# Transformer layer: causal attention with paired queries, norms, shared and routed MLP

A Trainium2 kernel in raw Bass, and a series of changes to it. Each change is traced through the code, then its result is given.

The kernel runs one layer over eight batches as a software pipeline: iteration i does attention for batch i, the MLP units of batch i - 1 and the closing norm of batch i - 2. The sync queue moves data by DMA, the tensor engine does matmuls and transposes, and the scalar engine does exponentials, tanh and the high halves of split operands. The vector engine does maxima, gating, bank evacuation and norms, and Pool does causal masks, low halves and norm scales. Scores live in four PSUM banks, probabilities in 18 slots of `prob`, and MLP units in a ring of three `h_full` slots that feed `h_hi` and `h_lo`. Counting semaphores order everything, and most waits name a batch base plus the position of a unit.

## The inputs

The reference program's inputs, by name, type and shape:

~~~text
L0_attn_x: float32 [8, 256, 256]
L0_attn_Wq1: float32 [256, 256]
L0_attn_Wq2: float32 [256, 256]
L0_attn_Wk: float32 [256, 256]
L0_attn_Wv: float32 [256, 256]
L0_attn_Wlam: float32 [256, 16]
L0_attn_Wo: float32 [256, 256]
L0_ffn_router_weight: float32 [8, 256]
L0_ffn_sh_gate: float32 [1024, 256]
L0_ffn_sh_up: float32 [1024, 256]
L0_ffn_sh_down: float32 [256, 1024]
L0_ffn_r_gate: float32 [128, 256]
L0_ffn_r_up: float32 [128, 256]
L0_ffn_r_down: float32 [256, 128]
~~~

## The kernel

This version passes the check below. Parts that the changes do not touch are left out, as marked.

~~~python
from contextlib import ExitStack
import concourse.bass as bass
from concourse import mybir
P = 128
B, T, D = 8, 256, 256
HEADS = 16
HEAD_DIM = D // HEADS
QHEADS = 2 * HEADS
INTER, MOE_INTER, ROUTED = 1024, 128, 8
TT = T // P
DK = D // P
FF_UNITS = (INTER + MOE_INTER) // P
SHARED_UNITS = INTER // P
QK_BLOCKS = 3 * D // P
Q_BLOCKS = 2 * D // P
QK_JOBS = QK_BLOCKS // 2
Q_JOBS = Q_BLOCKS // 2
BLOCK_HEADS = P // HEAD_DIM
PROJ_COLS = 4 * D + HEADS
PARITIES = 2
ROW_GROUP = 32
ROW_GROUPS = P // ROW_GROUP
MAX_ROWS = HEADS * (T // (P // 2))
GROUPS = 8
CONSTS = 6
ROUTER_STEPS = 5
LN_STEPS = 2 * TT
NORM1_STEPS = LN_STEPS
SCALE_STEPS = 4
SCALE_ROUND, SCALE_UNIT = 3, 2
LAST_STEPS = 3
V_COLS = 32
RING = 3
STACKS = 2
X_SLOTS = 3
HALF = P // 2
Q_TILES = T // HALF
KEY_BLOCKS = D // P
QUADS = ((0, 0, 2), (1, 0, 2), (2, 0, 1), (2, 1, 2), (3, 0, 1), (3, 1, 2))
S_UNITS = len(QUADS) * ROW_GROUPS
HEAD_GROUPS = HEADS // ROW_GROUPS
T_UNITS = 6 * HEAD_GROUPS
T_ROUNDS = ((0, 0), (0, 4), (0, 8), (1, 0), (1, 4), (1, 8))
T_ORDER = tuple((w, first + j) for w, first in T_ROUNDS for j in range(ROW_GROUPS))
CORNERS = 8
PROB_AT = (tuple(range(12)), (12, 13, 14, 15, 0, 1, 2, 3, 16, 17, 4, 5))
PROB_BLOCKS = 18
CAUSAL_ORDER = tuple((w, u) for w, u in T_ORDER if u >= CORNERS or u % 2)
DOWN_CHUNKS = 4
QK_AT = (1, 3, 5)
X1T_AT, ROUTER_AT, LOGIT_AT = 2, 3, 5
SHARED_AT, ROUTED_AT = (0, 1, 2, 4), 4
FF_FIRST, FF_MAX, FF_Y0, FF_Y1 = 0, range(1, 3), 7, 8
FF_ROUNDS = {0: 3, 1: 4, 2: 5, 5: 6}
H_ROUNDS = {0: 2, 1: 3, 2: 4, 3: 5}
PV_ROUNDS = {3: (0, 1), 4: (2, 3), 5: (4, 5, 6, 7)}
PROJ_CHUNKS = QK_JOBS + 1
W_PROJ = PROJ_CHUNKS
W_OUT = W_PROJ + 1
W_ROUTER = W_OUT + 1
SCALE = float(HEAD_DIM) ** -0.5
NEG = -3.0e38
EPS = 1e-5
F32 = mybir.dt.float32
F32R = mybir.dt.float32r
BF16 = mybir.dt.bfloat16
ALU = mybir.AluOpType
ACT = mybir.ActivationFunctionType
AX_X = mybir.AxisListType.X
AX_XY = mybir.AxisListType.XY
def build_layer(nc, x, xT, w_proj, w_out, w_gu, w_down, w_router, out):
    with ExitStack() as ctx:
        def sb(name, shape, dt=F32):
            return ctx.enter_context(nc.sbuf_tensor(name, shape, dt))
        def sem(name):
            return ctx.enter_context(nc.semaphore(name))
# ... lines 77 to 119 left out
        GU_PIECES = tuple((k, prob_flat[:, (k + 1) * slot_cols:(k + 1) * slot_cols + gu_cols]) for k in range(DK))
        DOWN_PIECES = ((slice(0, RING), mlp_out[:, 0:RING, :]), (slice(RING, 2 * RING), gate_t[:, :, :]),
                       (slice(2 * RING, FF_UNITS), h_full[:, :, :]))
        W_GATE_UP = len(GU_PIECES)
        W_DOWN = W_GATE_UP + len(DOWN_PIECES)
        def proj_chunk(c):
            return slice(c * 2 * P, (c + 1) * 2 * P if c < QK_JOBS else PROJ_COLS)
        ring = [ctx.enter_context(nc.psum_tensor(f"ring{k}", [P, 512], F32)) for k in range(RING)]
        ybank = [ctx.enter_context(nc.psum_tensor(f"ybank{k}", [P, 512], F32)) for k in range(2)]
        misc = ctx.enter_context(nc.psum_tensor("misc", [P, 512], F32))
        ff = [ctx.enter_context(nc.psum_tensor(f"ff{k}", [P, 512], F32)) for k in range(2)]
# ... lines 131 to 159 left out
        ATTN_STEPS = 1 + 3 * TT + NORM1_STEPS
        def is_first(b):
            return b == 0
        def spot(n):
            group, row = divmod(n, ROW_GROUPS)
            block, x = divmod(group, PARITIES)
            return slice(row * ROW_GROUP, (row + 1) * ROW_GROUP), x, block
        def psum_order(ap):
            return ap.rearrange("p (h i t) -> p h i t", h=2, i=Q_TILES)
        def query_order(ap):
            return ap.rearrange("p (i h t) -> p h i t", h=2, i=Q_TILES)
        def s_tile(u):
            i, first, end = QUADS[u // ROW_GROUPS]
            return i, u % ROW_GROUPS, range(first, end), (i + 1) * HALF
        def causal_count(b, w, u):
            return b * len(CAUSAL_ORDER) + CAUSAL_ORDER.index((w, u)) + 1
        def prob_of(w, u):
            return prob[:, PROB_AT[w][u], :]
        def exp_count(b, w, u):
            return b * T_UNITS + T_ORDER.index((w, u)) + 1
        def qk_bank(b, n):
            return (ybank[0], ybank[1], misc)[n] if is_first(b) else ybank[0]
        def v_bank(b, t):
            return ff[t] if is_first(b) else ring[1 + t]
        block = ctx.enter_context(nc.Block())
        @block.sync
        def _(sp):
            def load_xt(b):
                if not is_first(b):
                    sp.wait_ge(xt_hi_done, b)
                    sp.wait_ge(xt_lo_done, b)
                sp.dma_start(xt_raw[:, :, :], xT[b].rearrange("(k p) t -> p k t", p=P)).then_inc(xt_loaded, 16)
            def load_max(b):
                sp.wait_ge(max_copied, b + 1)
                for x in range(PARITIES):
                    first = (1 - x) * HEAD_DIM
                    rows = slice(first, first + (ROW_GROUPS - 1) * ROW_GROUP + 1, ROW_GROUP)
                    half = slice(x * (MAX_ROWS // 2), (x + 1) * (MAX_ROWS // 2))
                    sp.dma_start(q_rows[b % STACKS][rows, x, :, :], max_rows[half, :]).then_inc(max_loaded, 16)
            def load_x(b):
                if b > 0:
                    sp.wait_ge(x_loaded, b * 16)
                if b >= X_SLOTS:
                    sp.wait_ge(out_stored, (b - X_SLOTS + 1) * 16)
                elif b > 0:
                    sp.wait_ge(w_lo_done, W_ROUTER)
                sp.dma_start(xz[b % X_SLOTS][:, :, :], x[b].rearrange("(t p) d -> p t d", p=P)).then_inc(x_loaded, 16)
            def store_out(b):
                sp.wait_ge(out_done, (b + 1) * TT)
                sp.dma_start(out[b].rearrange("(t p) d -> p t d", p=P), xz[b % X_SLOTS][:, :, :]).then_inc(out_stored, 16)
            def iteration(i, has_last=True):
                load_x(i)
                if i + 2 < B:
                    load_xt(i + 2)
                load_max(i)
                if has_last:
                    store_out(i - 2)
            load_xt(0)
            for c in range(PROJ_CHUNKS):
                cols = proj_chunk(c)
                sp.dma_start(wp_raw[:, :, cols], w_proj[:, cols].rearrange("(k p) n -> p k n", p=P)).then_inc(wp_loaded[c], 16)
            load_xt(1)
            for k, raw in GU_PIECES:
                sp.dma_start(raw, w_gu[k * P:(k + 1) * P, :]).then_inc(wg_loaded[k], 16)
            sp.dma_start(wo_raw, w_out.rearrange("(k p) n -> p k n", p=P)).then_inc(wo_loaded, 16)
            sp.wait_ge(consts_made, 1)
            sp.dma_start(wr_raw[:, :, 0:ROUTED], w_router.rearrange("(k p) n -> p k n", p=P)).then_inc(wr_loaded, 16)
            for n, (units, raw) in enumerate(DOWN_PIECES):
                sp.dma_start(raw, w_down.rearrange("(n p) d -> p n d", p=P)[:, units, :]).then_inc(wd_loaded[n], 16)
            for i in range(B):
                iteration(i, has_last=i >= 2)
            store_out(B - 2)
            for t in range(TT):
                sp.wait_ge(out_done, (B - 1) * TT + t + 1)
                sp.dma_start(out[B - 1, t * P:(t + 1) * P, :], xz[(B - 1) % X_SLOTS][:, t, :]).then_inc(out_stored, 16)
            sp.wait_ge(out_stored, 16 * (B - 1 + TT))
        @block.gpsimd
        def _(pool):
            pool.memset(xz[2][:, :, :], 0.0).then_inc(consts_made, 1)
# ... lines 239 to 255 left out
            def split_xt(b):
                pool.wait_ge(xt_hi_done, b + 1)
                pool.tensor_tensor(xt_lo[:, :, :], xt_raw[:, :, :], xt_hi[:, :, :].bitcast(F32), ALU.subtract).then_inc(xt_lo_done, 1)
            def first_scale(b):
                base = b * SCALE_STEPS
                pool.wait_ge(attn_step, (b + 1) * ATTN_STEPS)
                if not is_first(b):
                    pool.wait_ge(x1_done, b * TT)
                pool.tensor_scalar(ln_t[:, 0, 0, :], ln_mv[:, 0, :, 1], 1.0, EPS, ALU.mult, ALU.add).then_inc(norm1_scale, 1)
# ... lines 265 to 269 left out
            def second_scale(b):
                pool.wait_ge(norm2_step, (b + 1) * LN_STEPS)
                if not is_first(b):
                    pool.wait_ge(out_done, b * TT)
                pool.tensor_scalar(ln_t[:, 1, 0, :], ln_mv[:, 1, :, 1], 1.0, EPS, ALU.mult, ALU.add).then_inc(norm2_scale, 1)
                pool.wait_ge(norm2_scale, 2 * b + 1)
                pool.tensor_tensor(ln_t[:, 1, 1, :], ln_t[:, 1, 0, :], minus_half[:, :], ALU.pow).then_inc(norm2_scale, 1)
            def split_weight(n, lo, raw, hi):
                pool.wait_ge(mlp_w_hi_done, n)
                pool.tensor_tensor(lo, raw, hi.bitcast(F32), ALU.subtract).then_inc(mlp_w_lo_done, 1)
            def h_rests(b, units):
                for n in units:
                    pool.wait_ge(h_hi_done, b * FF_UNITS + n + 1)
                    pool.tensor_tensor(h_lo[:, n, :], h_full[:, n % RING, :], h_hi[:, n, :].bitcast(F32),
                                       ALU.subtract).then_inc(h_lo_done, 1)
            def causal(b, pieces):
                for w, u in pieces:
                    if u < CORNERS:
                        last = PROB_AT[w][u]
                        v = prob[:, last - 1:last + 1, 0:T].rearrange("p x (i c) -> p x i c", i=2)
                    else:
                        v = prob_of(w, u).rearrange("p (x i c) -> p x i c", x=2, i=2)
                    pool.wait_ge(exp_done, exp_count(b, w, u))
                    pool.affine_select(out=v, in_=v, compare_op=ALU.is_ge, fill=0.0, base=0,
                                       pattern=[[0, 2], [HALF, 2], [0, 2], [1, HALF]], channel_multiplier=-1).then_inc(causal_done, 1)
            def causal_round(b, k):
                w, first = T_ROUNDS[k]
                causal(b, [(w, u) for u in range(first, first + ROW_GROUPS) if (w, u) in CAUSAL_ORDER])
            def add_shared(b):
                z = xz[b % X_SLOTS]
                pool.wait_ge(shared_copied, b + 1)
                pool.tensor_tensor(z[:, :, :], z[:, :, :], shared_out, ALU.add).then_inc(z2_shared_done, 1)
            def add_routed(b):
                z = xz[b % X_SLOTS]
                pool.wait_ge(routed_copied, (b + 1) * TT)
                pool.wait_ge(z2_shared_done, b + 1)
                pool.tensor_tensor(z[:, :, :], z[:, :, :], routed_out, ALU.add).then_inc(z2_done, TT)
            def iteration(i, has_next, has_prev, has_last):
                if has_next and has_prev:
                    split_xt(i + 1)
                if has_prev:
                    first_scale(i - 1)
                if has_last:
                    add_shared(i - 2)
                    add_routed(i - 2)
                if has_prev:
                    h_rests(i - 1, range(FF_MAX[-1]))
                for k in range(len(T_ROUNDS)):
                    causal_round(i, k)
                    if has_last and k == SCALE_ROUND:
                        second_scale(i - 2)
                    if has_prev and k in H_ROUNDS:
                        h_rests(i - 1, range(H_ROUNDS[k], H_ROUNDS[k] + 1))
                if has_prev:
                    h_rests(i - 1, range(FF_Y0 - 1, FF_UNITS))
            split_xt(1)
            for k, raw in GU_PIECES:
                split_weight(k + 1, wg_lo[:, k, :], raw, wg_hi[:, k, :])
            for n, (units, raw) in enumerate(DOWN_PIECES):
                split_weight(W_GATE_UP + n + 1, wd_lo[:, units, :], raw, wd_hi[:, units, :])
            for i in range(B):
                iteration(i, i + 1 < B, i >= 1, i >= 2)
            first_scale(B - 1)
            h_rests(B - 1, range(SCALE_UNIT))
            second_scale(B - 2)
            h_rests(B - 1, range(SCALE_UNIT, FF_UNITS))
            for t in range(TT):
                one = slice(t, t + 1)
                pool.wait_ge(last_norm_step, LAST_STEPS * (t + 1))
                if t == 0:
# ... lines 340 to 342 left out
                pool.tensor_tensor(ln_t[:, 1, 1, one], ln_t[:, 1, 0, one], minus_half[:, one], ALU.pow).then_inc(last_scale, 1)
        @block.scalar
        def _(act):
            def copy(o, i):
                return nc.scalar.activation(o, i, ACT.Copy)
            def split_xt(b):
                act.wait_ge(xt_loaded, (b + 1) * 16)
                copy(xt_hi[:, :, :], xt_raw[:, :, :]).then_inc(xt_hi_done, 1)
            def query_rows(b, n):
                act.wait_ge(qk_full, b * QK_JOBS + n + 1)
                if is_first(b) and n == 0:
                    act.wait_ge(parity_made, 2 * PARITIES)
                for x in range(PARITIES):
                    act.activation(query_order(q_rows[b % STACKS][:, x, n, :]), psum_order(qk_bank(b, n)[:, :]), ACT.Copy,
                                   scale=parity[:, x:x + 1]).then_inc(q_done, 1)
            def key_rows(b):
                act.wait_ge(qk_full, (b + 1) * QK_JOBS)
                for x in range(PARITIES):
                    act.activation(k_rows[b % STACKS][:, x, :, :], qk_bank(b, QK_JOBS - 1)[:, :].rearrange("p (n t) -> p n t", n=KEY_BLOCKS),
                                   ACT.Identity, bias=other_row[:, x:x + 1], scale=parity[:, x:x + 1]).then_inc(k_done, 1)
            def values(b, t):
                act.wait_ge(v_full, b * TT + t + 1)
                copy(v_ones[:, t, :, 0:HEAD_DIM], v_bank(b, t)[:, 0:D].rearrange("p (h d) -> p h d", h=HEADS)).then_inc(v_copied, 1)
                act.activation(lam_th[:, t, :], v_bank(b, t)[:, D:D + HEADS], ACT.Tanh, scale=0.5).then_inc(v_done, 1)
            def max_copy(b):
                act.wait_ge(maxT_full, b + 1)
                if not is_first(b):
                    act.wait_ge(max_loaded, b * (16 * PARITIES))
                copy(max_rows[:, :], misc[0:MAX_ROWS, 0:P]).then_inc(max_copied, 1)
            def exps(b, k):
                w, first = T_ROUNDS[k]
                if is_first(b) and k in (1, 3):
                    act.wait_ge(mlp_w_lo_done, 1 + k // 3)
                for j in range(ROW_GROUPS):
                    act.wait_ge(t_full, exp_count(b, w, first + j))
                    if j == 0 and k >= 4:
                        act.wait_ge(pv_full, b * GROUPS + 2 * (k - 3))
                    act.activation(prob_of(w, first + j), score_banks[j][:, :], ACT.Exp, scale=SCALE).then_inc(exp_done, 1)
            def gate_tanh(b, n):
                act.wait_ge(gu_full, b * FF_UNITS + n + 1)
                if is_first(b) and n == 0:
                    act.wait_ge(mlp_w_lo_done, W_DOWN)
                if n >= RING:
                    act.wait_ge(h_done, b * FF_UNITS + n - RING + 1)
                act.activation(gate_t[:, n % RING, :], ff[n % 2][:, 0:T], ACT.Tanh, scale=0.5).then_inc(gate_th_done, 1)
            def h_first(b, n):
                act.wait_ge(h_done, b * FF_UNITS + n + 1)
                copy(h_hi[:, n, :], h_full[:, n % RING, :]).then_inc(h_hi_done, 1)
            def mlp_units(b, units):
                for n in units:
                    gate_tanh(b, n)
                    if n > 0:
                        h_first(b, n - 1)
            def yT_first(b):
                act.wait_ge(yT_full, b + 1)
                copy(yT_hi[:, :, :], ybank[1][:, :].rearrange("p (k t) -> p k t", k=DK)).then_inc(yT_hi_done, 1)
            def first_norm(b):
                act.wait_ge(norm1_scale, (b + 1) * SCALE_STEPS)
                z = xz[b % X_SLOTS]
                for t in range(TT):
                    act.activation(z[:, t, :], z[:, t, :], ACT.Identity, bias=ln_shift[:, t:t + 1],
                                   scale=ln_t[:, 0, 1, t:t + 1]).then_inc(x1_done, 1)
            def x1T_first(b, bank=ybank[1]):
                act.wait_ge(x1T_full, b + 1)
                copy(x1T_hi[:, :, :], bank[:, :].rearrange("p (k t) -> p k t", k=DK)).then_inc(x1T_hi_done, 1)
            def router(b, bank=ff[0]):
                act.wait_ge(logitT_full, b + 1)
                copy(logitT[:, :], bank[0:ROUTED, 0:T]).then_inc(logitT_done, 1)
            def router_exp(b):
                act.wait_ge(router_step, b * ROUTER_STEPS + 1)
                act.activation(comb[:, 1, :], comb[:, 0, :], ACT.Exp).then_inc(top_exp_done, 1)
            def copy_shared(b):
                act.wait_ge(shared_full, b + 1)
                if not is_first(b):
                    act.wait_ge(z2_shared_done, b)
                copy(shared_out, ff[1][:, :].rearrange("p (t d) -> p t d", t=TT)).then_inc(shared_copied, 1)
            def scale_routed(b):
                act.wait_ge(routed_full, b + 1)
                act.wait_ge(router_step, (b + 1) * ROUTER_STEPS)
                if not is_first(b):
                    act.wait_ge(z2_done, b * TT)
                for t in range(TT):
                    act.activation(routed_out[:, t, :], ff[0][:, t * D:(t + 1) * D], ACT.Copy,
                                   scale=comb[:, 5, t:t + 1]).then_inc(routed_copied, 1)
            def iteration(i, has_next, has_prev, has_last):
                if has_next and has_prev:
                    split_xt(i + 1)
                if has_prev:
                    first_norm(i - 1)
                if has_next:
                    query_rows(i + 1, 0)
                if is_first(i):
                    split_gate_up(1)
                if has_prev:
                    x1T_first(i - 1)
                    router(i - 1)
                if has_next:
                    query_rows(i + 1, 1)
                if is_first(i):
                    split_weight(wo_hi[:, :, :], wo_raw, wo_loaded)
                    split_weight(wr_hi[:, :, :], wr_raw, wr_loaded)
                    for n, (units, raw) in enumerate(DOWN_PIECES):
                        split_weight(wd_hi[:, units, :], raw, wd_loaded[n], mlp_w_hi_done)
                if has_last:
                    copy_shared(i - 2)
                    scale_routed(i - 2)
                if has_next:
                    key_rows(i + 1)
                if has_prev:
                    router_exp(i - 1)
                    mlp_units(i - 1, (FF_FIRST,))
                max_copy(i)
                if has_prev:
                    mlp_units(i - 1, FF_MAX)
                for k in range(len(T_ROUNDS)):
                    exps(i, k)
                    if has_prev and k in FF_ROUNDS:
                        gate_tanh(i - 1, FF_ROUNDS[k])
                    if has_prev and k in H_ROUNDS:
                        h_first(i - 1, H_ROUNDS[k])
                if has_next:
                    values(i + 1, 0)
                if has_prev:
                    h_first(i - 1, FF_Y0 - 1)
                    gate_tanh(i - 1, FF_Y0)
                    gate_tanh(i - 1, FF_Y1)
                    h_first(i - 1, FF_Y0)
                yT_first(i)
                if has_prev:
                    h_first(i - 1, FF_Y1)
                if has_next:
                    values(i + 1, 1)
            def split_weight(hi, raw, loaded, done=w_hi_done):
                act.wait_ge(loaded, 16)
                copy(hi, raw).then_inc(done, 1)
            def split_gate_up(n):
                k, raw = GU_PIECES[n]
                split_weight(wg_hi[:, k, :], raw, wg_loaded[k], mlp_w_hi_done)
            split_xt(0)
            for c in range(QK_JOBS):
                split_weight(wp_hi[:, :, proj_chunk(c)], wp_raw[:, :, proj_chunk(c)], wp_loaded[c])
            query_rows(0, 0)
# ... lines 485 to 496 left out
            router(B - 1, ybank[1])
            mlp_units(B - 1, range(1))
            router_exp(B - 1)
            mlp_units(B - 1, range(1, FF_UNITS))
            h_first(B - 1, FF_UNITS - 1)
        @block.tensor
        def _(pe):
            def product(o, lhs_hi, lhs_lo, rhs_hi, rhs_lo, first, last):
                pe.matmul(o, lhs_lo, rhs_hi, start=first, stop=False)
                pe.matmul(o, lhs_hi, rhs_lo, start=False, stop=False)
                return pe.matmul(o, lhs_hi, rhs_hi, start=False, stop=last)
# ... lines 508 to 526 left out
            def v_job(b, t):
                q = slice(t * P, (t + 1) * P)
                w = slice(3 * D, PROJ_COLS)
                for k in range(DK):
                    mm = product(v_bank(b, t)[:, 0:D + HEADS], xt_hi[:, k, q], xt_lo[:, k, q], wp_hi[:, k, w], wp_lo[:, k, w],
                                 k == 0, k == DK - 1)
                mm.then_inc(v_full, 1)
            def quad(b, q):
                units = range(q * ROW_GROUPS, (q + 1) * ROW_GROUPS)
                if q == 0:
                    pe.wait_ge(q_done, (b + 1) * (Q_JOBS * PARITIES))
                    pe.wait_ge(k_done, (b + 1) * PARITIES)
                    if is_first(b):
                        pe.wait_ge(consts_made, CONSTS)
                    else:
                        pe.wait_ge(v_done, (b + 1) * TT)
                for u in units:
                    if q > 0:
                        pe.wait_ge(max_done, b * S_UNITS + u - ROW_GROUPS + 1)
                    elif not is_first(b):
                        pe.wait_ge(exp_done, b * T_UNITS - ROW_GROUPS + u + 1)
                    i, row, parities, keys = s_tile(u)
                    heads = len(parities) * Q_JOBS
                    o = score_banks[row][:, 0:heads * keys].rearrange("p (h k) -> p h k", k=keys)
                    pe.matmul(o[:, :, keys - HALF:keys], ident_b[:, :], mask_b[:, :].unsqueeze(1).to_broadcast([P, heads, HALF]),
                              start=True, stop=False, skip_group_check=True)
                i, _, parities, keys = s_tile(units[0])
                tiles = [(x, block) for x in parities for block in range(Q_JOBS)]
                for j, (x, block) in enumerate(tiles):
                    for row in range(ROW_GROUPS):
                        rows = slice(row * ROW_GROUP, (row + 1) * ROW_GROUP)
                        mm = pe.matmul(score_banks[row][:, j * keys:(j + 1) * keys], q_rows[b % STACKS][rows, x, block, i * P:(i + 1) * P],
                                       k_rows[b % STACKS][rows, x, block, 0:keys], start=False, stop=True, skip_group_check=True)
                        if j == len(tiles) - 1:
                            mm.then_inc(s_full, 1)
            def max_job(b, has_prev):
                pe.wait_ge(max_done, (b + 1) * S_UNITS)
                mm = pe.transpose(misc[0:MAX_ROWS, 0:P], neg_max[:, :, :, :, :].rearrange("p x r n i -> p (x r n i)"), ident[:, :])
                mm.then_inc(maxT_full, 1)
            def t_round(b, k):
                w, first = T_ROUNDS[k]
                halves = range(2) if first == CORNERS else range(1)
                for half in halves:
                    for j in range(ROW_GROUPS):
                        if half == 0 and k == 0:
                            pe.wait_ge(max_loaded, (b + 1) * (16 * PARITIES))
                        elif half == 0:
                            pe.wait_ge(exp_done, b * T_UNITS + (k - 1) * ROW_GROUPS + j + 1)
                        if first == CORNERS:
                            rows, x, block = spot((2 * w + half) * ROW_GROUPS + j)
                            o, keys, tokens = score_banks[j][:, half * T:(half + 1) * T], slice(P, T), slice(T, 2 * T)
                        else:
                            rows, x, block = spot(2 * w * ROW_GROUPS + first + j)
                            o, keys, tokens = score_banks[j][:, :], slice(0, P), slice(0, 2 * T)
                        mm = pe.matmul(o, k_rows[b % STACKS][rows, x, block, keys], q_rows[b % STACKS][rows, x, block, tokens], start=True, stop=True)
                        if half == halves[-1]:
                            mm.then_inc(t_full, 1)
            def pv_group(b, g, has_next):
                bank = ybank[g % 2]
                if g >= 2:
                    pe.wait_ge(yv_done, b * GROUPS + g - 1)
                elif g == 0 and has_next:
                    pe.wait_ge(k_done, (b + 2) * PARITIES)
                elif g == 0:
                    pe.wait_ge(z1_done, b)
                elif is_first(b):
                    pe.wait_ge(q_done, Q_JOBS * PARITIES)
                else:
                    pe.wait_ge(top_done, b * TT)
                w, pair = divmod(g, HEAD_GROUPS)
                side, row = pair // 2, 2 * (pair % 2)
                for t in range(TT):
                    pe.wait_ge(causal_done, causal_count(b, w, (2 * pair + 1, CORNERS + row + 1)[t]))
                    for j in range(4):
                        if t == 0:
                            p = prob_of(w, 2 * pair + j // 2).rearrange("p (i h t) -> p h i t", h=2, t=HALF)[:, j % 2, :, :]
                        else:
                            p = prob_of(w, CORNERS + row + j // 2).rearrange("p (x i h t) -> p x h i t", x=2, h=2, t=HALF)[:, side, j % 2, :, :]
                        mm = pe.matmul(bank[V_COLS * j:V_COLS * (j + 1), t * P:T], v_ones[:, t, 2 * g + j // 2, :], p,
                                       start=(t == 0), stop=(t == TT - 1))
                mm.then_inc(pv_full, 1)
            def y_jobs(b, t):
                for k, (done, full) in enumerate(((y1_done, y1_full), (y2_done, y2_full))):
                    if t == 0:
                        pe.wait_ge(yv_done, b * GROUPS + (k + 1) * (GROUPS // 2))
                        pe.wait_ge(yv_done, b * GROUPS + GROUPS - 1 + k)
                    else:
                        pe.wait_ge(done, b * TT + t)
                    for j in range(4):
                        mm = pe.transpose(ybank[k][:, j * P:(j + 1) * P], yv[:, 4 * k + j, t * P:(t + 1) * P], ident[:, :])
                    mm.then_inc(full, 1)
            def yT_job(b):
                pe.wait_ge(y2_done, (b + 1) * TT)
                for t in range(TT):
                    pe.wait_ge(y_done, b * TT + t + 1)
                    for k in range(DK):
                        mm = pe.transpose(ybank[1][:, k * T + t * P:k * T + (t + 1) * P], y1[:, t, k * P:(k + 1) * P], ident[:, :])
                mm.then_inc(yT_full, 1)
# ... lines 625 to 637 left out
            def x1T_job(b, bank=ybank[1]):
                pe.wait_ge(yT_lo_done, b + 1)
                for t in range(TT):
                    pe.wait_ge(x1_done, b * TT + t + 1)
                    for k in range(DK):
                        mm = pe.transpose(bank[:, k * T + t * P:k * T + (t + 1) * P], xz[b % X_SLOTS][:, t, k * P:(k + 1) * P], ident[:, :])
                mm.then_inc(x1T_full, 1)
            def gu_units(b, units, router_first=True):
                for n in units:
# ... lines 647 to 661 left out
                    if is_first(b) and n == 0:
                        pe.wait_ge(mlp_w_lo_done, W_GATE_UP)
                    for j in range(2):
                        f = slice((2 * n + j) * P, (2 * n + j + 1) * P)
# ... lines 666 to 680 left out
            def logit_job(b, bank=ybank[1]):
                pe.wait_ge(x1T_lo_done, b + 1)
                pe.wait_ge(logitT_done, b + 1)
                for t in range(TT):
                    mm = pe.transpose(bank[:, t * ROUTED:(t + 1) * ROUTED], logitT[:, t * P:(t + 1) * P], ident[0:ROUTED, 0:ROUTED])
                mm.then_inc(logit_full, 1)
            def down(bank, t, units, first, last):
                for n in units:
                    q = slice(t * P, (t + 1) * P)
                    mm = product(bank[:, t * D:(t + 1) * D], h_hi[:, n, q], h_lo[:, n, q], wd_hi[:, n, :], wd_lo[:, n, :],
                                 n == first, n == last)
                return mm
            def shared_chunk(b, c, bank=ff[1]):
                half = SHARED_UNITS * TT // DOWN_CHUNKS
                t, n = divmod(c * half, SHARED_UNITS)
                if t == 0:
                    pe.wait_ge(h_lo_done, b * FF_UNITS + n + half)
                mm = down(bank, t, range(n, n + half), 0, SHARED_UNITS - 1)
                if c == DOWN_CHUNKS - 1:
                    mm.then_inc(shared_full, 1)
            def routed_job(b, bank=ff[0]):
                if bank is ff[0]:
                    pe.wait_ge(logitT_done, b + 2)
                pe.wait_ge(h_lo_done, (b + 1) * FF_UNITS)
                for t in range(TT):
                    mm = down(bank, t, range(SHARED_UNITS, FF_UNITS), SHARED_UNITS, FF_UNITS - 1)
                mm.then_inc(routed_full, 1)
            def iteration(i, has_next, has_prev, has_last):
                if i == 2:
                    pe.wait_ge(mlp_w_lo_done, W_DOWN)
                for q in range(len(QUADS)):
                    if q > 0 or is_first(i):
# ... lines 713 to 776 left out
        def _(dve):
            def stepper(semaphore, done):
                count = [done]
                def step(ins):
                    count[0] = count[0] + 1
                    ins.then_inc(semaphore, 1)
                def settle():
                    dve.wait_ge(semaphore, count[0])
                return step, settle
            def norm_stats(which, z, step, settle):
                for t in range(TT):
                    step(dve.bn_stats(ln_stats[:, which, t, :], z[:, t, :]))
            def norm_mean(which, step, settle):
                settle()
                for t in range(TT):
                    step(dve.bn_aggr(ln_mv[:, which, t, :], ln_stats[:, which, t, :]))
            def split_xt(b):
                dve.wait_ge(xt_hi_done, b + 1)
                dve.tensor_tensor(xt_lo[:, :, :], xt_raw[:, :, :], xt_hi[:, :, :].bitcast(F32), ALU.subtract).then_inc(xt_lo_done, 1)
            def row_max(b, u):
                dve.wait_ge(s_full, b * S_UNITS + u + 1)
                i, row, parities, keys = s_tile(u)
                scores = score_banks[row][:, 0:len(parities) * Q_JOBS * keys].rearrange("p (x n k) -> p x n k", x=len(parities), n=Q_JOBS)
                dve.tensor_reduce(neg_max[:, parities.start:parities.stop, row, :, i], scores, AX_X, ALU.max, negate=True).then_inc(max_done, 1)
            def row_maxima(b, q):
                for u in range(q * ROW_GROUPS, (q + 1) * ROW_GROUPS):
                    row_max(b, u)
            def make_parity():
                dve.wait_ge(consts_made, 2)
                columns = ident[:, :].rearrange("p (r x d) -> p x r d", x=PARITIES, d=HEAD_DIM)
                for x in range(PARITIES):
                    dve.tensor_reduce(parity[:, x:x + 1], columns[:, x, :, :], AX_XY, ALU.add).then_inc(parity_made, 1)
                    dve.tensor_reduce(other_row[:, x:x + 1], columns[:, 1 - x, :, 0], AX_X, ALU.add).then_inc(parity_made, 1)
            def mlp_unit(b, n):
                dve.wait_ge(gate_th_done, b * FF_UNITS + n + 1)
                dve.scalar_tensor_tensor(gate_t[:, n % RING, :], gate_t[:, n % RING, :], 1.0, ff[n % 2][:, 0:T], ALU.add,
                                         ALU.mult).then_inc(gate_done, 1)
                dve.wait_ge(gate_done, b * FF_UNITS + n + 1)
                if n >= RING:
                    dve.wait_ge(h_lo_done, b * FF_UNITS + n - RING + 1)
                dve.scalar_tensor_tensor(h_full[:, n % RING, :], gate_t[:, n % RING, :], 0.5, ff[n % 2][:, T:2 * T], ALU.mult,
                                         ALU.mult).then_inc(h_done, 1)
            def evacuate_pv(b, g):
                dve.wait_ge(pv_full, b * GROUPS + g + 1)
                dve.tensor_copy(yv[:, g, :], ybank[g % 2][:, 0:T]).then_inc(yv_done, 1)
            def normalize_y(b, t, step, settle):
                def heads(bank):
                    return bank[:, :].rearrange("p (h c) -> p h c", c=V_COLS)
                def wide(r):
                    return r.unsqueeze(2).to_broadcast([P, HEADS, HEAD_DIM])
# ... lines 827 to 842 left out
            def yT_second(b):
                dve.wait_ge(yT_hi_done, b + 1)
                dve.tensor_tensor(yT_lo[:, :, :], ybank[1][:, :].rearrange("p (k t) -> p k t", k=DK), yT_hi[:, :, :].bitcast(F32),
                                  ALU.subtract).then_inc(yT_lo_done, 1)
            def add_input(b):
                dve.wait_ge(wo_full, b + 1)
                dve.wait_ge(x_loaded, (b + 1) * 16)
                z = xz[b % X_SLOTS]
                dve.tensor_tensor(z[:, :, :], ybank[0][:, :].rearrange("p (t d) -> p t d", t=TT), z[:, :, :], ALU.add).then_inc(z1_done, 1)
                dve.wait_ge(z1_done, b + 1)
            def x1T_second(b, bank=ybank[1]):
                dve.wait_ge(x1T_hi_done, b + 1)
                dve.tensor_tensor(x1T_lo[:, :, :], bank[:, :].rearrange("p (k t) -> p k t", k=DK), x1T_hi[:, :, :].bitcast(F32),
                                  ALU.subtract).then_inc(x1T_lo_done, 1)
            def router_top(b, step, bank=ybank[1]):
                dve.wait_ge(logit_full, b + 1)
                for t in range(TT):
                    dve.max(top8[:, t, :], bank[:, t * ROUTED:(t + 1) * ROUTED]).then_inc(top_done, 1)
                dve.wait_ge(top_done, (b + 1) * TT)
                step(dve.tensor_tensor(comb[:, 0, :], top8[:, :, 1], top8[:, :, 0], ALU.subtract))
# ... lines 863 to 871 left out
            def add_shared(b, bank=ff[1]):
                z = xz[b % X_SLOTS]
                dve.wait_ge(shared_full, b + 1)
                dve.tensor_tensor(z[:, :, :], bank[:, :].rearrange("p (t d) -> p t d", t=TT), z[:, :, :], ALU.add).then_inc(z2_shared_done, 1)
            def add_routed(b, bank=ff[0]):
                z = xz[b % X_SLOTS]
                dve.wait_ge(routed_full, b + 1)
                dve.wait_ge(z2_shared_done, b + 1)
                dve.wait_ge(router_step, (b + 1) * ROUTER_STEPS)
                for t in range(TT):
                    dve.scalar_tensor_tensor(z[:, t, :], bank[:, t * D:(t + 1) * D], comb[:, 5, t:t + 1], z[:, t, :], ALU.mult,
                                             ALU.add).then_inc(z2_done, 1)
            def second_norm_start(b, step, settle):
                dve.wait_ge(z2_done, (b + 1) * TT)
                norm_stats(1, xz[b % X_SLOTS], step, settle)
                norm_mean(1, step, settle)
            def second_norm_end(b):
                dve.wait_ge(norm2_scale, 2 * (b + 1))
                z = xz[b % X_SLOTS]
                for t in range(TT):
                    dve.tensor_scalar(z[:, t, :], z[:, t, :], ln_mv[:, 1, t, 0:1], ln_t[:, 1, 1, t:t + 1], ALU.subtract,
                                      ALU.mult).then_inc(out_done, 1)
# ... lines 894 to 908 left out
            def split_weight(n, lo, raw, hi):
                dve.wait_ge(w_hi_done, n)
                dve.tensor_tensor(lo, raw, hi.bitcast(F32), ALU.subtract).then_inc(w_lo_done, 1)
            def iteration(i, has_prev, has_last):
# ... lines 913 to 919 left out
                for q in range(len(QUADS)):
                    if q > 0 or not has_prev:
                        row_maxima(i, q)
                    if has_prev and q == X1T_AT:
                        x1T_second(i - 1)
                    if has_prev and q == LOGIT_AT:
                        router_top(i - 1, router_steps[0])
                if not has_prev:
                    split_weight(W_OUT, wo_lo[:, :, :], wo_raw, wo_hi[:, :, :])
                    split_weight(W_ROUTER, wr_lo[:, :, :], wr_raw, wr_hi[:, :, :])
                    dve.wait_ge(v_done, TT)
                if has_prev:
                    mlp_unit(i - 1, FF_FIRST)
                attn[0](dve.tensor_scalar(lam[:, :, :], lam_th[:, :, :], 0.5, 0.5, ALU.mult, ALU.add))
                if has_prev:
                    for n in FF_MAX:
                        mlp_unit(i - 1, n)
                        if n == FF_MAX[0]:
                            router_sum(i - 1, *router_steps)
                for k in range(len(T_ROUNDS)):
                    if has_prev and k in FF_ROUNDS:
                        mlp_unit(i - 1, FF_ROUNDS[k])
                    if has_last and k == 2:
                        second_norm_start(i - 2, *norm2)
                    for g in PV_ROUNDS.get(k, ()):
                        evacuate_pv(i, g)
                    if has_last and k == SCALE_ROUND + 1:
                        second_norm_end(i - 2)
                normalize_y(i, 0, *attn)
                if has_prev:
                    mlp_unit(i - 1, FF_Y0)
                normalize_y(i, 1, *attn)
                if has_prev:
                    mlp_unit(i - 1, FF_Y1)
                yT_second(i)
                if i + 1 < B:
                    row_maxima(i + 1, 0)
                add_input(i)
# ... lines 958 to 963 left out
            for i in range(B):
                iteration(i, i >= 1, i >= 2)
            first = stepper(attn_step, B * ATTN_STEPS - NORM1_STEPS + TT)
            norm_mean(0, *first)
            x1T_second(B - 1, misc)
            add_shared(B - 2)
# ... lines 970 to 984 left out
_OUT = ((B, T, D), "float32")
def kernel(**inputs):
# ... lines 987 to 1006 left out
    args = {n: nc.dram_tensor(n, v.shape, mybir.dt.from_np(v.dtype), kind="ExternalInput").ap() for n, v in arrays.items()}
    out = nc.dram_tensor("out", _OUT[0], F32, kind="ExternalOutput").ap()
# ... lines 1009 to 1011 left out
~~~

## The check

Each version is built for the chip and then run in the instruction-level simulator with its race detector on. The run must end, and the outputs must be finite and agree with the reference within bounds. A version can fail by a data race (a PSUM bank conflict among them), a semaphore race, a deadlock, NaN or inf, wrong values, a read of memory that it has not written, or a refusal by the build. The simulator fills memory that was never written with NaN and refuses most reads of bytes that still belong to an earlier tile.

## Change 1, to the kernel above

~~~diff
--- before.py
+++ after.py
@@ -52,7 +52,6 @@
 SHARED_AT, ROUTED_AT = (0, 1, 2, 4), 4
 FF_FIRST, FF_MAX, FF_Y0, FF_Y1 = 0, range(1, 3), 7, 8
 FF_ROUNDS = {0: 3, 1: 4, 2: 5, 5: 6}
-H_ROUNDS = {0: 2, 1: 3, 2: 4, 3: 5}
 PV_ROUNDS = {3: (0, 1), 4: (2, 3), 5: (4, 5, 6, 7)}
 PROJ_CHUNKS = QK_JOBS + 1
 W_PROJ = PROJ_CHUNKS
@@ -197,8 +196,6 @@
                     half = slice(x * (MAX_ROWS // 2), (x + 1) * (MAX_ROWS // 2))
                     sp.dma_start(q_rows[b % STACKS][rows, x, :, :], max_rows[half, :]).then_inc(max_loaded, 16)
             def load_x(b):
-                if b > 0:
-                    sp.wait_ge(x_loaded, b * 16)
                 if b >= X_SLOTS:
                     sp.wait_ge(out_stored, (b - X_SLOTS + 1) * 16)
                 elif b > 0:
@@ -313,15 +310,15 @@
                     add_shared(i - 2)
                     add_routed(i - 2)
                 if has_prev:
-                    h_rests(i - 1, range(FF_MAX[-1]))
+                    h_rests(i - 1, range(FF_MAX[-1] + 1))
                 for k in range(len(T_ROUNDS)):
                     causal_round(i, k)
                     if has_last and k == SCALE_ROUND:
                         second_scale(i - 2)
-                    if has_prev and k in H_ROUNDS:
-                        h_rests(i - 1, range(H_ROUNDS[k], H_ROUNDS[k] + 1))
-                if has_prev:
-                    h_rests(i - 1, range(FF_Y0 - 1, FF_UNITS))
+                    if has_prev and k in FF_ROUNDS:
+                        h_rests(i - 1, range(FF_ROUNDS[k], FF_ROUNDS[k] + 1))
+                if has_prev:
+                    h_rests(i - 1, range(FF_Y0, FF_UNITS))
             split_xt(1)
             for k, raw in GU_PIECES:
                 split_weight(k + 1, wg_lo[:, k, :], raw, wg_hi[:, k, :])
@@ -457,15 +454,13 @@
                 for k in range(len(T_ROUNDS)):
                     exps(i, k)
                     if has_prev and k in FF_ROUNDS:
-                        gate_tanh(i - 1, FF_ROUNDS[k])
-                    if has_prev and k in H_ROUNDS:
-                        h_first(i - 1, H_ROUNDS[k])
+                        mlp_units(i - 1, (FF_ROUNDS[k],))
                 if has_next:
                     values(i + 1, 0)
                 if has_prev:
-                    h_first(i - 1, FF_Y0 - 1)
                     gate_tanh(i - 1, FF_Y0)
                     gate_tanh(i - 1, FF_Y1)
+                    h_first(i - 1, FF_Y0 - 1)
                     h_first(i - 1, FF_Y0)
                 yT_first(i)
                 if has_prev:
~~~

It drops load_x's wait on x_loaded and, replacing H_ROUNDS with FF_ROUNDS, runs h_first through mlp_units in the attention rounds, moves h_first(FF_Y0 - 1) behind two gate_tanh calls, and shifts Pool's h_rests to match. Two things are to be checked: whether x_loaded reaching (b + 1) * 16 in add_input proves batch b's load landed, and whether Pool's h_hi_done wait for unit 5 precedes second_scale without a wait cycle.

SP issues `load_x(0)` into `xz[0]`, and in `iteration(1)` it issues `load_x(1)` into `xz[1]`. With its first wait gone, `load_x(1)` stands behind `load_max(0)` and `sp.wait_ge(w_lo_done, W_ROUTER)`, a count of 6 from weight splits; neither tells whether batch 0 has landed. Both loads add to `x_loaded`, and each spans 128 partitions, so each adds 16 single increments from 16 DMA engines.

The Trainium skill, in "DMA: Bandwidth & Descriptors", says that two DMAs in flight on one semaphore can fill a count together. For b = 0, `dve.wait_ge(x_loaded, (b + 1) * 16)` can pass on 15 increments of load 0 and one of load 1. `add_input(0)` then reads rows of `xz[0]` that have not arrived.

Pool waits for unit 5 after `causal_round(i, 2)`, before `second_scale`. The scalar engine posts it after `exps` 4 and 5, whose `pv_full` waits cover groups 0 to 3. Those need w = 0 masks, from Pool's rounds 0 to 2, and evacuations 0 and 1, in the vector engine's round 3, ahead of `second_norm_end`, so no cycle runs through them. The count on `x_loaded` is not.

Verdict: it fails with a semaphore race.

Result: the version failed with a semaphore race.

~~~text
SemaphoreRace: DVE (I-6366) waits for semaphore $101 x_loaded >= 16, which can be met by SP (I-68) (incremented it to 16) and also by SP (I-76) (incremented it to 32): on hardware the wait may pass after either.
~~~

## Change 2, to the kernel above

This one passes the check and is taken as given; later changes start from it.

~~~diff
--- before.py
+++ after.py
@@ -27,7 +27,7 @@
 LN_STEPS = 2 * TT
 NORM1_STEPS = LN_STEPS
 SCALE_STEPS = 4
-SCALE_ROUND, SCALE_UNIT = 3, 2
+SCALE_ROUND, SCALE_UNIT = 6, 2
 LAST_STEPS = 3
 V_COLS = 32
 RING = 3
@@ -40,8 +40,9 @@
 S_UNITS = len(QUADS) * ROW_GROUPS
 HEAD_GROUPS = HEADS // ROW_GROUPS
 T_UNITS = 6 * HEAD_GROUPS
-T_ROUNDS = ((0, 0), (0, 4), (0, 8), (1, 0), (1, 4), (1, 8))
-T_ORDER = tuple((w, first + j) for w, first in T_ROUNDS for j in range(ROW_GROUPS))
+PAIR = 2
+T_ROUNDS = tuple((w, first) for w in range(2) for first in range(0, 12, PAIR))
+T_ORDER = tuple((w, first + j) for w, first in T_ROUNDS for j in range(PAIR))
 CORNERS = 8
 PROB_AT = (tuple(range(12)), (12, 13, 14, 15, 0, 1, 2, 3, 16, 17, 4, 5))
 PROB_BLOCKS = 18
@@ -51,9 +52,9 @@
 X1T_AT, ROUTER_AT, LOGIT_AT = 2, 3, 5
 SHARED_AT, ROUTED_AT = (0, 1, 2, 4), 4
 FF_FIRST, FF_MAX, FF_Y0, FF_Y1 = 0, range(1, 3), 7, 8
-FF_ROUNDS = {0: 3, 1: 4, 2: 5, 5: 6}
-H_ROUNDS = {0: 2, 1: 3, 2: 4, 3: 5}
-PV_ROUNDS = {3: (0, 1), 4: (2, 3), 5: (4, 5, 6, 7)}
+FF_ROUNDS = {1: 3, 2: 4, 4: 5, 9: 6}
+H_ROUNDS = {1: 2, 2: 3, 4: 4, 6: 5}
+PV_ROUNDS = {6: (0, 1), 7: (2, 3), 11: (4, 5, 6, 7)}
 PROJ_CHUNKS = QK_JOBS + 1
 W_PROJ = PROJ_CHUNKS
 W_OUT = W_PROJ + 1
@@ -294,7 +295,7 @@
                                        pattern=[[0, 2], [HALF, 2], [0, 2], [1, HALF]], channel_multiplier=-1).then_inc(causal_done, 1)
             def causal_round(b, k):
                 w, first = T_ROUNDS[k]
-                causal(b, [(w, u) for u in range(first, first + ROW_GROUPS) if (w, u) in CAUSAL_ORDER])
+                causal(b, [(w, u) for u in range(first, first + PAIR) if (w, u) in CAUSAL_ORDER])
             def add_shared(b):
                 z = xz[b % X_SLOTS]
                 pool.wait_ge(shared_copied, b + 1)
@@ -371,13 +372,13 @@
                 copy(max_rows[:, :], misc[0:MAX_ROWS, 0:P]).then_inc(max_copied, 1)
             def exps(b, k):
                 w, first = T_ROUNDS[k]
-                if is_first(b) and k in (1, 3):
-                    act.wait_ge(mlp_w_lo_done, 1 + k // 3)
-                for j in range(ROW_GROUPS):
+                if is_first(b) and k in (2, 6):
+                    act.wait_ge(mlp_w_lo_done, 1 + k // 6)
+                for j in range(PAIR):
                     act.wait_ge(t_full, exp_count(b, w, first + j))
-                    if j == 0 and k >= 4:
-                        act.wait_ge(pv_full, b * GROUPS + 2 * (k - 3))
-                    act.activation(prob_of(w, first + j), score_banks[j][:, :], ACT.Exp, scale=SCALE).then_inc(exp_done, 1)
+                    if j == 0 and k in (8, 11):
+                        act.wait_ge(pv_full, b * GROUPS + (2 if k == 8 else 4))
+                    act.activation(prob_of(w, first + j), score_banks[(first + j) % ROW_GROUPS][:, :], ACT.Exp, scale=SCALE).then_inc(exp_done, 1)
             def gate_tanh(b, n):
                 act.wait_ge(gu_full, b * FF_UNITS + n + 1)
                 if is_first(b) and n == 0:
@@ -463,9 +464,9 @@
                 if has_next:
                     values(i + 1, 0)
                 if has_prev:
-                    h_first(i - 1, FF_Y0 - 1)
                     gate_tanh(i - 1, FF_Y0)
                     gate_tanh(i - 1, FF_Y1)
+                    h_first(i - 1, FF_Y0 - 1)
                     h_first(i - 1, FF_Y0)
                 yT_first(i)
                 if has_prev:
@@ -565,18 +566,19 @@
                 mm.then_inc(maxT_full, 1)
             def t_round(b, k):
                 w, first = T_ROUNDS[k]
-                halves = range(2) if first == CORNERS else range(1)
+                halves = range(2) if first >= CORNERS else range(1)
                 for half in halves:
-                    for j in range(ROW_GROUPS):
-                        if half == 0 and k == 0:
+                    for u in range(first, first + PAIR):
+                        j = u % ROW_GROUPS
+                        if half == 0 and k < 2:
                             pe.wait_ge(max_loaded, (b + 1) * (16 * PARITIES))
                         elif half == 0:
-                            pe.wait_ge(exp_done, b * T_UNITS + (k - 1) * ROW_GROUPS + j + 1)
-                        if first == CORNERS:
+                            pe.wait_ge(exp_done, b * T_UNITS + (k - 2) * PAIR + u - first + 1)
+                        if first >= CORNERS:
                             rows, x, block = spot((2 * w + half) * ROW_GROUPS + j)
                             o, keys, tokens = score_banks[j][:, half * T:(half + 1) * T], slice(P, T), slice(T, 2 * T)
                         else:
-                            rows, x, block = spot(2 * w * ROW_GROUPS + first + j)
+                            rows, x, block = spot(2 * w * ROW_GROUPS + u)
                             o, keys, tokens = score_banks[j][:, :], slice(0, P), slice(0, 2 * T)
                         mm = pe.matmul(o, k_rows[b % STACKS][rows, x, block, keys], q_rows[b % STACKS][rows, x, block, tokens], start=True, stop=True)
                         if half == halves[-1]:
~~~

## Change 3, on top of change 2

~~~diff
--- before.py
+++ after.py
@@ -314,7 +314,7 @@
                     add_shared(i - 2)
                     add_routed(i - 2)
                 if has_prev:
-                    h_rests(i - 1, range(FF_MAX[-1]))
+                    h_rests(i - 1, range(FF_MAX[-1] + 1))
                 for k in range(len(T_ROUNDS)):
                     causal_round(i, k)
                     if has_last and k == SCALE_ROUND:
@@ -941,7 +941,7 @@
                 for k in range(len(T_ROUNDS)):
                     if has_prev and k in FF_ROUNDS:
                         mlp_unit(i - 1, FF_ROUNDS[k])
-                    if has_last and k == 2:
+                    if has_last and k == 5:
                         second_norm_start(i - 2, *norm2)
                     for g in PV_ROUNDS.get(k, ()):
                         evacuate_pv(i, g)
~~~

It extends Pool's h_rests call ahead of the rounds to range(FF_MAX[-1] + 1), with H_ROUNDS unchanged, and moves the vector engine's second_norm_start from round 2 to round 5. Two things are to be checked: whether second_norm_start at round 5 supplies norm2_step to second_scale in time for second_norm_end without a wait cycle, and whether h_lo_done rises exactly once per unit, as its waiters count.

`second_norm_start` now stands in the vector engine's round 5 and posts `LN_STEPS` = 4 increments on `norm2_step`. It waits for `z2_done`, which Pool's `add_routed` posts ahead of its rounds. `second_scale` waits for those four in Pool's round `SCALE_ROUND` = 6, and `second_norm_end` waits for `norm2_scale` in round 7. Rounds 5, 6 and 7 follow one another, so this place holds.

Ahead of the rounds Pool now runs `h_rests` for units 0, 1 and 2, and `H_ROUNDS = {1: 2, 2: 3, 4: 4, 6: 5}` runs unit 2 again in round 1. Both subtracts write `h_lo[:, 2, :]` and wait for the same `h_hi_done` count, 3 for batch 0. The masks between them wait for `exp_done`, so the second write is not ordered after the first one's completion: a race in batch 0. The Trainium skill's "GPSIMD Engine Reference" has each core finish its share of one instruction before it starts the next, so on a chip the repeated write itself should follow the first.

The extra increment is a second fault: `mlp_unit` of unit 6 waits for 4, which the duplicate supplies, so that count no longer names unit 3's rest. It needs the duplicate write to finish first.

Verdict: it fails with a data race.

Result: the version failed with a data race.

~~~text
RaceCondition: Single-core race (core 0)
WRITE(h_lo) without proper synchronization with prior op WRITE(h_lo) which is Pool instruction #46, but this WRITE is only synchronized with Pool instructions through #43.
Prior Instruction I-235 :  PL TensorTensor wait:S[h_hi_done]>=3 out=[dt.float32r@h_lo_set+512:[[2304, 128], [1, 256]]] in=[dt.float32@h_full_set+512:[[768, 128], [1, 256]], dt.float32@h_hi_set+512:[[2304, 128], [1, 256]]] op=AluOpType.subtract  update:S[h_lo_done]++1
Current Instruction I-241 :  PL TensorTensor wait:S[h_hi_done]>=3 out=[dt.float32r@h_lo_set+512:[[2304, 128], [1, 256]]] in=[dt.float32@h_full_set+512:[[768, 128], [1, 256]], dt.float32@h_hi_set+512:[[2304, 128], [1, 256]]] op=AluOpType.subtract  update:S[h_lo_done]++1
~~~

## Change 4, on top of change 2

~~~diff
--- before.py
+++ after.py
@@ -295,7 +295,7 @@
                                        pattern=[[0, 2], [HALF, 2], [0, 2], [1, HALF]], channel_multiplier=-1).then_inc(causal_done, 1)
             def causal_round(b, k):
                 w, first = T_ROUNDS[k]
-                causal(b, [(w, u) for u in range(first, first + PAIR) if (w, u) in CAUSAL_ORDER])
+                causal(b, [(w, u) for u in range(first, first + ROW_GROUPS) if (w, u) in CAUSAL_ORDER])
             def add_shared(b):
                 z = xz[b % X_SLOTS]
                 pool.wait_ge(shared_copied, b + 1)
@@ -941,7 +941,7 @@
                 for k in range(len(T_ROUNDS)):
                     if has_prev and k in FF_ROUNDS:
                         mlp_unit(i - 1, FF_ROUNDS[k])
-                    if has_last and k == 2:
+                    if has_last and k == 5:
                         second_norm_start(i - 2, *norm2)
                     for g in PV_ROUNDS.get(k, ()):
                         evacuate_pv(i, g)
~~~

It makes Pool's causal_round scan ROW_GROUPS units from first instead of PAIR, and moves the vector engine's second_norm_start from round 2 to round 5. Two things are to be checked: whether causal_done rises once per entry of CAUSAL_ORDER, in that order, so that causal_count names the right unit in pv_group, and whether second_norm_start, second_scale and second_norm_end still follow one another without a wait cycle.

`T_ROUNDS` advances by `PAIR` = 2, but each `causal_round` now scans four units. Round 0 takes u = 1 and 3; round 1 takes u = 3 and 5; round 2 takes 5 and 7. Unit 3 is therefore masked twice in a row in batch 0, where no `h_rests` call intervenes. Both selects read and write slots 2 and 3 of `prob` in place, and both wait for `exp_done` at 4. The first one's `causal_done` is not awaited before the second reads its output: an unordered read after write on Pool.

By the Trainium skill's "GPSIMD Engine Reference" each core finishes its share of one instruction before it starts the next, and a second mask of the same slots changes nothing, so a chip should tolerate this repeat. The counts would not survive it: `causal_count(0, 0, 9)` is 6, yet the first six increments are u = 1, 3, 3, 5, 5, 7, so `pv_group` could read unmasked slots. The repeat is Pool's third mask and comes before that sixth one.

`second_norm_start` in round 5, `second_scale` in Pool's round 6 and `second_norm_end` in round 7 stay in sequence. The masks break the version.

Verdict: it fails with a data race.

Result: the version failed with a data race.

~~~text
RaceCondition: Single-core race (core 0)
READ(prob) without proper synchronization with prior op WRITE(prob) which is Pool instruction #24, but this READ is only synchronized with Pool instructions through #17.
Prior Instruction I-192 :  PL TensorScalarAffineSelect wait:S[exp_done]>=4 out=[dt.float32@prob_set+1024:[[9216, 128], [512, 2], [1, 256]]] in=[R[Pool_zero], dt.float32@prob_set+1024:[[9216, 128], [512, 2], [1, 256]]] base=0 pattern=[[0, 2], [64, 2], [0, 2], [1, 64]] channel_multiplier=-1 compare_op=AluOpType.is_ge fill_value=nan  update:S[causal_done]++1
[cut]
~~~
